# A change to a kernel

A Trainium2 kernel in raw Bass. Each change is traced through the code before it is run; then its result is given, and at the end why.

## The inputs

The reference program's inputs, by name, type and shape:

~~~text
x: float32 [512, 512]
src: int32 [16384]
dst: int32 [16384]
edge_type_4: int32 [16384]
edge_weight: float32 [16384]
L0_gnn_W: float32 [512, 512]
L0_gnn_b: float32 [512]
L0_gnn_diffusion_weights: float32 [4]
L1_gnn_W_self: float32 [512, 512]
L1_gnn_b_self: float32 [512]
L1_gnn_W_rel: float32 [4, 512, 512]
L1_gnn_b_rel: float32 [4, 512]
L1_gnn_ln1_g: float32 [512]
L1_gnn_ln1_b: float32 [512]
L1_gnn_ln2_g: float32 [512]
L1_gnn_ln2_b: float32 [512]
L1_gnn_W_ffn1: float32 [512, 1024]
L1_gnn_b_ffn1: float32 [1024]
L1_gnn_W_ffn2: float32 [1024, 512]
L1_gnn_b_ffn2: float32 [512]
L2_gnn_weight: float32 [512, 512]
L2_gnn_bias: float32 [512]
L3_gnn_Wl1: float32 [512, 512]
L3_gnn_bl1: float32 [512]
L3_gnn_Wr1: float32 [512, 512]
L3_gnn_Wl2: float32 [512, 512]
L3_gnn_bl2: float32 [512]
L3_gnn_Wr2: float32 [512, 512]
~~~

## The kernel

This version passes the check below. Parts that the changes do not touch are left out, as marked.

~~~python
from contextlib import ExitStack
import concourse.bass as bass
from concourse import mybir
F32 = mybir.dt.float32
F32R = mybir.dt.float32r
BF16 = mybir.dt.bfloat16
F16 = mybir.dt.float16
I32 = mybir.dt.int32
ALU = mybir.AluOpType
ACT = mybir.ActivationFunctionType
AX = mybir.AxisListType
PE, DVE = mybir.EngineType.PE, mybir.EngineType.DVE
P = 128
N = 512
D = 512
E = 16384
R = 4
NT = N // P
KT = D // P
CH = E // P
# ... lines 21 to 38 stand in the diff
    with ExitStack() as keep:
        def sem(name):
# ... lines 41 to 47 stand in the diff
        psum = [keep.enter_context(nc.psum_tensor(f"bank{i}", [P, 512], F32)) for i in range(8)]
        eye = sb("eye", [P, 2 * N - P], F32)
        eps = sb("eps", [P, 1], F32)
        slow_flag = sb("slow_flag", [P, 1], I32)
        def load_flag(engine, kind):
            return engine.to_reg(nc.values_load_multi_w_load_instructions(
                slow_flag[0:1, 0:1], [kind], min_val=0, max_val=1,
                skip_runtime_bounds_check_because="the chip writes 0 or 1")[1][0])
        build_matrices(nc, sem, wall, x, ident, ones, eye, eps, slow_flag, load_flag, psum, x_in, src_in, dst_in, typ_in,
                       wgt_in, w0_in, b0_in)
        run_blocks(nc, sem, wall, x, ident, ones, eye, eps, load_flag, psum, x_in, dw_in, wself_in, bself_in, wrel_in, brel_in,
                   g1_in, be1_in, g2_in, be2_in, wf1_in, bf1_in, wf2_in, bf2_in, w2_in, b2_in,
                   wl1_in, bl1_in, wr1_in, wl2_in, bl2_in, wr2_in, out)
def build_matrices(nc, sem, wall, x, ident, ones, eye, eps, slow_flag, load_flag, psum, x_in, src_in, dst_in, typ_in,
                   wgt_in, w0_in, b0_in):
    with ExitStack() as ctx:
# ... lines 64 to 76 stand in the diff
        viol = sb("viol", [P, 4], F32)
        first_chunk = sb("first_chunk", [P, NW], I32)
        stats = sb("stats0", [P, NT, 6], F32)
        mean_var = sb("mean_var0", [P, NT, 2], F32)
# ... lines 81 to 87 stand in the diff
        h = room[3][:, 0:NT * D].rearrange("p (t n) -> p t n", t=NT)
        taken = [0]
        def small(*shape):
            size = 1
            for n in shape:
                size *= n
            ap = room[1][:, taken[0]:taken[0] + size]
            taken[0] += size
            return ap.rearrange("p (a b) -> p a b", a=shape[0]) if len(shape) == 2 else ap
        e_int = small(3, P).bitcast(I32)
        e_wgt = small(P)
# ... lines 99 to 110 stand in the diff
        const_set, const_ready = sem("const_set"), sem("const_ready")
        iota_ready, eye_set = sem("iota_ready"), sem("eye_set")
        edges_ready, edges_t_ready = sem("edges_ready"), sem("edges_t_ready")
        cmp_ready, cmp_sum_ready, plan_ready = sem("cmp_ready"), sem("cmp_sum_ready"), sem("plan_ready")
# ... lines 115 to 126 stand in the diff
            return nc.values_load_multi_w_load_instructions(
                first_chunk[0:1, bass.ds(i * UNROLL, UNROLL)], [kind], min_val=0, max_val=CH - WC,
                skip_runtime_bounds_check_because="clamped to that on the chip")[1]
        block = ctx.enter_context(nc.Block())
        @block.sync
        def _(sp):
            sp.dma_start(e_int[:, 0, :], dst_in.rearrange(chunked, e=P)).then_inc(dst_loaded, 16)
            sp.wait_ge(next_set, 1)
            sp.dma_start(next_dst_i[0:CH - 1, :], dst_in.rearrange(chunked, e=P)[1:CH, 0:1],
                         allow_slow_non_contiguous=True).then_inc(next_loaded, 16)
            sp.dma_start(x[:], x_in.rearrange("(t p) f -> p t f", p=P)).then_inc(x_loaded, 16)
            sp.dma_start(w0, w0_in.rearrange("(k p) n -> p k n", p=P)).then_inc(w0_loaded, 16)
        @block.gpsimd
# ... lines 140 to 171 stand in the diff
            act.dma_start(e_int[:, 2, :], typ_in.rearrange(chunked, e=P)).then_inc(typ_loaded, 16)
            act.dma_start(e_wgt, wgt_in.rearrange(chunked, e=P)).then_inc(wgt_loaded, 16)
            act.wait_ge(const_ready, 4)
            for t in range(NT):
                act.wait_ge(var_ready, t + 1)
# ... lines 177 to 182 left out
            for t in range(NT):
                act.wait_ge(t_ready, t + 1)
                act.activation(h_t[:, :, t * P:(t + 1) * P], t_bank[t % 2][:].rearrange("p (k n) -> p k n", k=KT),
                               ACT.Copy).then_inc(t_out, 1)
            act.wait_ge(plan_ready, 2)
# ... lines 188 to 213 stand in the diff
            def link(ins):
                links[0] += 1
                ins.then_inc(chain_sem, 1)
                dve.wait_ge(chain_sem, links[0])
            dve.wait_ge(dst_loaded, 16)
            dve.tensor_copy(e_f32[:, 0, :], e_int[:, 0, :]).then_inc(edges_ready, 1)
            dve.wait_ge(src_loaded, 16)
            dve.tensor_copy(e_f32[:, 1, :], e_int[:, 1, :]).then_inc(edges_ready, 1)
            dve.wait_ge(typ_loaded, 16)
            dve.scalar_tensor_tensor(e_f32[:, 2, :], e_int[:, 2, :], float(N), e_int[:, 0, :], ALU.mult, ALU.add)\
                .then_inc(edges_ready, 1)
            dve.wait_ge(edges_ready, 1)
            dve.wait_ge(const_ready, 3)
            dve.tensor_scalar(chunk_cmp[:, 0, :], win_lo[:], e_f32[:, 0, P - 1:P], None, ALU.is_gt).then_inc(cmp_ready, 1)
            link(dve.tensor_scalar(span[:, 0, :], win_lo[:], float(WD), None, ALU.add))
            dve.tensor_scalar(chunk_cmp[:, 1, :], span[:, 0, :], e_f32[:, 0, 0:1], None, ALU.is_gt).then_inc(cmp_ready, 1)
            dve.wait_ge(next_loaded, 16)
            link(dve.tensor_copy(next_dst[:], next_dst_i[:]))
            dve.tensor_tensor(viol[:, 1:2], e_f32[:, 0, P - 1:P], next_dst[:], ALU.is_gt).then_inc(cmp_ready, 1)
            link(dve.tensor_tensor(disorder[:, 0:P - 1], e_f32[:, 0, 0:P - 1], e_f32[:, 0, 1:P], ALU.is_gt))
            dve.tensor_reduce(viol[:, 0:1], disorder[:, 0:P - 1], AX.X, ALU.add).then_inc(cmp_ready, 1)
            dve.wait_ge(x_loaded, 16)
            for t in range(NT):
                link(dve.bn_stats(stats[:, t, :], x[:, t, :]))
                dve.bn_aggr(mean_var[:, t, :], stats[:, t, :]).then_inc(var_ready, 1)
            dve.wait_ge(std_ready, NT)
            link(dve.reciprocal(rstd[:], std[:]))
# ... lines 241 to 249 stand in the diff
            link(dve.tensor_copy(part_b[:, 1, :], rest[:, 0, :]))
            link(dve.tensor_tensor(rest[:, 1, :], rest[:, 0, :], part_b[:, 1, :], ALU.subtract))
            link(dve.tensor_copy(part_b[:, 2, :], rest[:, 1, :]))
            link(dve.tensor_copy(parts[:].rearrange("p c v -> p v c"), part_b))
# ... lines 254 to 293 stand in the diff
                for m in range(NT):
# ... lines 295 to 306 stand in the diff
                dve.memset(slow_src, 0.0).then_inc(slow_free, 1)
                with dve.Fori(0, R) as r:
                    with dve.Fori(0, CH) as c:
# ... lines 310 to 327 stand in the diff
            pe.wait_ge(edges_ready, 2)
            pe.transpose(edge_bank[:, 0:P], e_f32[:, 1, :], ident[:]).then_inc(edges_t_ready, 1)
            pe.wait_ge(edges_ready, 3)
            pe.transpose(edge_bank[:, P:2 * P], e_f32[:, 2, :], ident[:]).then_inc(edges_t_ready, 1)
# ... lines 332 to 337 stand in the diff
                .then_inc(cmp_sum_ready, 1)
            for t in range(NT):
                pe.wait_ge(h_ready, t + 1)
                if t >= 2:
                    pe.wait_ge(t_out, t - 1)
                for k in range(KT):
                    ins = pe.transpose(t_bank[t % 2][:, k * P:(k + 1) * P], h[:, t, k * P:(k + 1) * P], ident[:])
                ins.then_inc(t_ready, 1)
            pe.wait_ge(w0_loaded, 16)
            for m in range(NT):
                pe.wait_ge(t_out, m + 1)
                for k in range(KT):
                    ins = pe.matmul(proj_bank[m][:], h_t[:, k, m * P:(m + 1) * P], w0[:, k, :],
                                    start=(k == 0), stop=(k == KT - 1))
                ins.then_inc(proj_ready, 1)
            pe.wait_ge(plan_ready, 2)
            slow = load_flag(pe, PE)
# ... lines 355 to 396 stand in the diff
                for t in range(NT):
                    pe.matmul(psum[NT + t][:], zeros[:, 0:P], zeros, start=True, stop=False)
                with pe.Fori(0, R) as r:
# ... lines 400 to 410 stand in the diff
                        ins = pe.matmul(psum[t][:], zeros[:, 0:P], zeros, start=False, stop=True)
                    ins.then_inc(slow_sum, 1)
                    pe.wait_ge(slow_out, r * NT + NT)
                for t in range(NT):
                    ins = pe.matmul(psum[NT + t][:], zeros[:, 0:P], zeros, start=False, stop=True)
                ins.then_inc(slow_cnt, 1)
# ... lines 417 to 422 left out
def run_blocks(nc, sem, wall, x, ident, ones, eye, eps, load_flag, psum, x_in, dw_in, wself_in, bself_in, wrel_in, brel_in,
               g1_in, be1_in, g2_in, be2_in, wf1_in, bf1_in, wf2_in, bf2_in, w2_in, b2_in,
               wl1_in, bl1_in, wr1_in, wl2_in, bl2_in, wr2_in, out):
    with ExitStack() as ctx:
        def sb(name, shape, dt):
            return ctx.enter_context(nc.sbuf_tensor(name, shape, dt))
        slots = sb("slots", [P, 8, KT * D], F32)
        def place(n, k=KT):
            return slots[:, n:n + k // KT, :].rearrange("p a (k n) -> p (a k) n", k=KT)
        wself, wrel = place(1), [place(2 + r) for r in range(R)]
        msg = [place(6), place(7), place(0), place(1)]
        wgt_sum = place(7)
        wf1 = slots[:, 2:4, :].rearrange("p a n -> p (a n)").rearrange("p (k n) -> p k n", k=KT)
        wf2 = place(4, GT)
        hid = place(6, GT)
        w2 = place(0)
# ... lines 439 to 446 stand in the diff
        hi = [sb(f"hi{i}", [P, NT, D], F32R) for i in range(2)]
        lo = [sb(f"lo{i}", [P, NT, D], F32R) for i in range(2)]
        cnt_r = sb("cnt_r", [P, NT, N], F32R)
        both_ways = sb("both_ways", [P, 2, N], F32)
        bias = sb("bias", [P, 6 + R, D], F32)
        bself, g1, be1, g2, be2, bf2 = (bias[:, i, :] for i in range(6))
        brel = [bias[:, 6 + r, :] for r in range(R)]
# ... lines 454 to 469 left out
        inv_cnt = sb("inv_cnt", [P, N], F32)
# ... lines 471 to 473 left out
        wrel_loaded = [sem(f"wrel{r}_loaded") for r in range(R)]
# ... lines 475 to 477 left out
        cnt_r_ready = sem("cnt_r_ready")
        wgt_add, self_biased, ffn_biased, ln2_biased = sem("wgt_add"), sem("self_biased"), sem("ffn_biased"), sem("ln2_biased")
# ... lines 480 to 502 left out
        main, t_bank, cnt_bank, misc_bank = psum[0:4], psum[4:6], psum[6], psum[7]
        hop_bank = [None, psum[0:4], psum[4:8], psum[0:4]]
# ... lines 505 to 510 left out
        def _(sp):
            sp.dma_start(dw[:], row(dw_in)).then_inc(dw_loaded, 16)
            sp.dma_start(wself, tiled(wself_in)).then_inc(wself_loaded, 16)
            for to, of in ((bself, bself_in), (g1, g1_in), (be1, be1_in), (g2, g2_in), (be2, be2_in), (bf2, bf2_in)):
                sp.dma_start(to, row(of)).then_inc(rows_loaded, 16)
            for r in range(R):
# ... lines 517 to 522 left out
            for r in range(R):
                sp.dma_start(wrel[r], tiled(wrel_in[r])).then_inc(wrel_loaded[r], 16)
            sp.wait_ge(msg_ready, R * NT)
# ... lines 526 to 538 left out
            sp.wait_ge(out_stored, 16 * NT)
        @block.gpsimd
        def _(pool):
            for t in range(NT):
# ... lines 543 to 553 stand in the diff
                pool.tensor_tensor(h[:, t, :], h[:, t, :], bself, ALU.add).then_inc(self_biased, 1)
                pool.wait_ge(h_ready[TO_REL], t + 1)
                pool.tensor_tensor(x[:, t, :], x[:, t, :], be2, ALU.add).then_inc(ln2_biased, 1)
            pool.wait_ge(msg_out, R * NT)
            for to, of in ((b2, b2_in), (bl1, bl1_in), (bl2, bl2_in)):
                pool.dma_start(to, row(of)).then_inc(late_rows_loaded, 16)
            for t in range(NT):
                pool.wait_ge(t_ready, use_of(H_FFN, t) + 1)
                pool.tensor_tensor(h[:, t, :], h[:, t, :], bf2, ALU.add).then_inc(ffn_biased, 1)
            pool.wait_ge(late_rows_loaded, 16 * 3)
            for t in range(NT):
                pool.wait_ge(h_ready[TO_GCN], t + 1)
                pool.tensor_tensor(x[:, t, :], x[:, t, :], b2, ALU.add).then_inc(gcn_biased, 1)
            for t in range(NT):
                pool.wait_ge(h_ready[TO_SAGE], t + 1)
                pool.wait_ge(split_hi[0], t + 1)
                pool.tensor_tensor(x[:, t, :], x[:, t, :], bl2, ALU.add).then_inc(sage_biased, 1)
        @block.scalar
        def _(act):
# ... lines 573 to 579 left out
            def empty(use, to):
                act.wait_ge(t_ready, use + 1)
                act.activation(to, t_bank[use % 2][:].rearrange("p (a n) -> p a n", n=to.shape[-1]) if len(to.shape) == 3
                               else t_bank[use % 2][:], ACT.Copy).then_inc(t_out, 1)
# ... lines 584 to 587 left out
            for m in range(NT):
                act.activation(hi[0][:, m, :], x[:, m, :], ACT.Copy).then_inc(hi_ready, 1)
            act.wait_ge(inv_row_ready, 1)
            for i in range(1, HOPS):
                for m in range(NT):
                    act.wait_ge(hop_ready, (i - 1) * NT + m + 1)
                    act.activation(hi[i % 2][:, m, :], hop_bank[i][m][:], ACT.Copy, scale=inv_row[:, m:m + 1])\
# ... lines 595 to 612 left out
            for g in range(GT):
                act.wait_ge(up_ready, g + 1)
                act.activation(hid[:, g, :], main[g % 4][:], ACT.Gelu, bias=bf1[:, g:g + 1]).then_inc(up_out, 1)
# ... lines 616 to 623 left out
            for m in range(NT):
                act.wait_ge(sup_ready, m + 1)
                act.activation(hi[0][:, m, :], main[m][:], ACT.Copy, scale=inv_root[:, m:m + 1]).then_inc(sup_hi, 1)
# ... lines 627 to 648 left out
        def _(dve):
            links = [0]
            def link(ins):
                links[0] += 1
                ins.then_inc(chain_sem, 1)
                dve.wait_ge(chain_sem, links[0])
            def moments(n, t, rows):
                link(dve.bn_stats(stats[:, t, :], rows))
                dve.bn_aggr(mean_var[:, t, :], stats[:, t, :]).then_inc(var_ready[n], 1)
            def inverse_std(n, t):
                dve.wait_ge(std_ready[n], t + 1)
                link(dve.reciprocal(rstd[:, t:t + 1], std[:, t:t + 1]))
            def scale_and_shift(n, t):
                inverse_std(n, t)
                dve.tensor_scalar(shift[:, t:t + 1], mean_var[:, t, 0:1], rstd[:, t:t + 1], -1.0, ALU.mult, ALU.mult)\
                    .then_inc(shift_ready[n], 1)
            def affine_norm(n, t, rows, gain, plus, to):
                inverse_std(n, t)
                link(dve.scalar_tensor_tensor(rows, rows, mean_var[:, t, 0:1], gain, ALU.subtract, ALU.mult))
                return dve.scalar_tensor_tensor(to, rows, rstd[:, t:t + 1], plus, ALU.mult, ALU.add)
            def eye_of(t):
                return eye[:, N - P - t * P:2 * N - P - t * P]
            for t in range(NT):
                dve.wait_ge(cnt_t_ready, t + 1)
                half = misc_bank if t % 2 else cnt_bank
                link(dve.tensor_tensor(both_ways[:, t % 2, :], half[:], count[t], ALU.add))
                dve.scalar_tensor_tensor(adj[:, t, :], both_ways[:, t % 2, :], 0.0, eye_of(t), ALU.is_gt, ALU.add,
# ... lines 676 to 683 left out
            for m in range(NT):
                dve.tensor_scalar(h[:, m, :], x[:, m, :], dw[:, 0:1], None, ALU.mult).then_inc(acc_ready, 1)
            for i in range(1, HOPS + 1):
                for m in range(NT):
                    rows = hop_bank[i][m]
                    if i < HOPS:
                        dve.wait_ge(hi_ready, i * NT + m + 1)
                        dve.scalar_tensor_tensor(lo[i % 2][:, m, :], rows[:], inv_row[:, m:m + 1],
                                                 hi[i % 2][:, m, :].bitcast(F32), ALU.mult, ALU.subtract).then_inc(lo_ready, 1)
# ... lines 693 to 706 left out
            for m in range(NT):
                dve.wait_ge(self_ready, m + 1)
                dve.wait_ge(self_biased, m + 1)
                dve.tensor_tensor(h[:, m, :], main[m][:], h[:, m, :], ALU.add).then_inc(self_out, 1)
# ... lines 711 to 713 left out
            dve.tensor_scalar(out_deg[:], out_deg[:], 1.0, None, ALU.add).then_inc(deg_ready, 1)
            dve.wait_ge(rel_rows_loaded, 16 * R)
            for r in range(R):
                for m in range(NT):
                    dve.wait_ge(msg_ready, r * NT + m + 1)
                    dve.tensor_tensor(msg[r][:, m, :], main[m][:], brel[r], ALU.add).then_inc(msg_out, 1)
# ... lines 720 to 730 left out
            for m in range(NT):
                dve.wait_ge(down_ready, m + 1)
                dve.wait_ge(ffn_biased, m + 1)
                dve.tensor_tensor(h[:, m, :], main[m][:], h[:, m, :], ALU.add).then_inc(down_out, 1)
# ... lines 735 to 740 left out
            def gcn_adjacency(t):
                dve.wait_ge(cnt_t_ready, NT + t + 1)
                half = misc_bank if t % 2 else cnt_bank
                dve.scalar_tensor_tensor(adj[:, t, :], half[:], 0.0, eye_of(t), ALU.is_gt, ALU.add).then_inc(cnt_t_out, 1)
            dve.wait_ge(inv_root_ready, 1)
            for half in range(2):
                pair = (2 * half, 2 * half + 1)
                for t in pair:
                    gcn_adjacency(t)
                for m in pair:
                    dve.wait_ge(sup_hi, m + 1)
                    dve.scalar_tensor_tensor(lo[0][:, m, :], main[m][:], inv_root[:, m:m + 1], hi[0][:, m, :].bitcast(F32),
                                             ALU.mult, ALU.subtract).then_inc(sup_out, 1)
            def split_rows(layer, t, ready):
                dve.wait_ge(ready, t + 1)
                dve.wait_ge(split_hi[layer], t + 1)
                dve.tensor_tensor(lo[1 - layer][:, t, :], h[:, t, :], hi[1 - layer][:, t, :].bitcast(F32), ALU.subtract)\
                    .then_inc(split_ready[layer], 1)
            for m in range(NT):
                dve.wait_ge(gcn_ready, m + 1)
                dve.wait_ge(gcn_biased, m + 1)
                dve.scalar_tensor_tensor(x[:, m, :], main[m][:], inv_root[:, m:m + 1], x[:, m, :], ALU.mult, ALU.add)\
# ... lines 763 to 770 left out
            link(dve.tensor_scalar(inv_cnt[:], cnt_bank[:], 1.0, None, ALU.max))
            link(dve.reciprocal(inv_cnt[:], inv_cnt[:]))
            for layer in range(2):
                for k in range(KT):
                    dve.wait_ge(mean_ready[layer], k + 1)
                    dve.tensor_tensor(agg_t[layer][:, k, :], main[k][:], inv_cnt[:], ALU.mult).then_inc(mean_out[layer], 1)
                for m in range(NT):
                    dve.wait_ge(sage_ready[layer], m + 1)
                    if layer == 0:
                        dve.wait_ge(late_rows_loaded, 16 * 3)
                        dve.tensor_tensor(h[:, m, :], main[m][:], bl1, ALU.add).then_inc(sage_out[0], 1)
                        if m > 0:
                            split_rows(1, m - 1, relu_ready)
                    else:
                        dve.wait_ge(sage_biased, m + 1)
                        dve.tensor_tensor(x[:, m, :], main[m][:], x[:, m, :], ALU.add).then_inc(sage_out[1], 1)
# ... lines 787 to 789 left out
        def _(pe):
            slow = load_flag(pe, PE)
            def fill(use, blocks):
                if use >= 2:
                    pe.wait_ge(t_out, use - 1)
                for i, b in enumerate(blocks):
                    ins = pe.transpose(t_bank[use % 2][:, i * P:(i + 1) * P], b, ident[:])
                ins.then_inc(t_ready, 1)
            def fill_h(what, t, ready):
                pe.wait_ge(ready, t + 1)
                fill(use_of(what, t), [h[:, t, k * P:(k + 1) * P] for k in range(KT)])
            def fill_sage(what, q, k):
                pe.wait_ge(sage_loaded[q], 16)
                fill(use_of(what, k), [sage_raw[q][:, o, k * P:(k + 1) * P] for o in range(KT)])
            def transposed(what, t):
                pe.wait_ge(t_out, use_of(what, t) + 1)
            def product(bank, pairs, start=True, stop=True):
                for i, (left, right) in enumerate(pairs):
                    ins = pe.matmul(bank, left, right, start=start and i == 0, stop=stop and i == len(pairs) - 1)
                return ins
            def tile(t):
                return slice(t * P, (t + 1) * P)
            def rows_by(weight, m):
                return [(h_t[:, k, tile(m)], weight[:, k, :]) for k in range(KT)]
            def transpose_counts(base, tiles):
                for t in tiles:
                    n = base + t
# ... lines 817 to 819 left out
                    for s in range(NT):
                        ins = pe.transpose(bank[:, tile(s)], count[s][:, tile(t)], ident[:])
                    ins.then_inc(cnt_t_ready, 1)
# ... lines 823 to 845 left out
            pe.wait_ge(wgt_add, R - 1)
            pe.wait_ge(acc_ready, (HOPS - 1 + 1) * NT)
            for m in range(NT):
                ins = product(cnt_bank[:, m:m + 1], [(wgt_sum[:, s, tile(m)], ones[:, 0:1]) for s in range(NT)])
            ins.then_inc(wgt_deg_ready, 1)
            pe.wait_ge(wself_loaded, 16)
            fill_h(H_REL, 0, h_ready[TO_REL])
            for m in range(NT):
# ... lines 854 to 857 left out
                product(main[m][:], rows_by(wself, m)).then_inc(self_ready, 1)
            for r in range(R):
                pe.wait_ge(wrel_loaded[r], 16)
                for m in range(NT):
# ... lines 862 to 864 left out
                        pe.wait_ge(msg_out, (r - 1) * NT + m + 1)
                    product(main[m][:], rows_by(wrel[r], m)).then_inc(msg_ready, 1)
            for m in range(NT):
                for r in range(R):
# ... lines 869 to 875 stand in the diff
                    fill_h(H_FFN, m - 1, h_ready[MID])
            pe.wait_ge(wf1_loaded, 16)
            def up(g, nodes):
                return product(main[g % 4][:, nodes], [(wf1[:, k, tile(g)], h_t[:, k, nodes]) for k in range(KT)])
            transposed(H_FFN, NT - 2)
            for g in range(4):
                pe.wait_ge(agg_out, g + 1)
                up(g, slice(0, N - P))
# ... lines 884 to 886 left out
            for g in range(4):
                up(g, slice(N - P, N)).then_inc(up_ready, 1)
            for g in range(4, GT):
                pe.wait_ge(up_out, g - 3)
                up(g, slice(0, N)).then_inc(up_ready, 1)
            pe.wait_ge(wf2_loaded, 16)
            for m in range(NT):
                for g in range(GT):
# ... lines 895 to 898 left out
                    ins = pe.matmul(main[m][:], hid[:, g, tile(m)], wf2[:, g, :], start=(g == 0), stop=(g == GT - 1))
                ins.then_inc(down_ready, 1)
# ... lines 901 to 906 left out
            for m in range(NT):
                transposed(H_GCN, m)
                pe.wait_ge(down_out, m + 1)
                product(main[m][:], rows_by(w2, m)).then_inc(sup_ready, 1)
# ... lines 911 to 918 left out
            for m in range(NT):
                pairs = [(adj[:, s, tile(m)], part[0][:, s, :]) for part in (hi, lo) for s in range(NT)]
                product(main[m][:], pairs).then_inc(gcn_ready, 1)
# ... lines 922 to 924 left out
            product(cnt_bank[:], [(ones[:], count[s]) for s in range(NT)]).then_inc(cnt_ready, 1)
            def means(layer, exact):
                def rows_ready(s):
                    pe.wait_ge(split_ready[layer], s + 1)
                def pairs_of(k, s):
                    if exact:
                        return [(part[1 - layer][:, s, tile(k)], cnt_r[:, s, :]) for part in (hi, lo)]
                    return [(h[:, s, tile(k)], count[s])]
# ... lines 933 to 938 left out
                sums_over_nodes(main, pairs_of, rows_ready, mean_ready[layer], between)
            for layer in range(2):
                what = (H_SAGE1, H_SAGE2)[layer]
                if layer == 0:
# ... lines 943 to 945 left out
                    pe.wait_ge(cnt_r_ready, 1)
                else:
                    pe.wait_ge(sage_out[0], NT)
                with pe.If_eq(slow, 0):
                    means(layer, True)
                with pe.If_ne(slow, 0):
                    means(layer, False)
                wl, wr = 2 * layer, 2 * layer + 1
                for m in range(NT):
                    transposed(what, m)
                    pe.wait_ge(mean_out[layer], m + 1)
                    product(main[m][:], [(h_t[:, k, tile(m)], sage(wr, k)) for k in range(KT)], stop=False)
                    if m == 0:
                        pe.wait_ge(mean_out[layer], KT)
                    product(main[m][:], [(agg_t[layer][:, k, tile(m)], sage(wl, k)) for k in range(KT)], start=False)\
# ... lines 961 to 963 left out
_INS = ['x', 'src', 'dst', 'edge_type_4', 'edge_weight', 'L0_gnn_W', 'L0_gnn_b', 'L0_gnn_diffusion_weights',
# ... lines 965 to 967 left out
def kernel(**inputs):
# ... lines 969 to 978 left out
    args.append(nc.dram_tensor("out", (N, D), F32, kind="ExternalOutput").ap())
# ... lines 980 to 982 left out
~~~

## The check

Each version is built for the chip and then run in the instruction-level simulator with its race detector on. The run must end, and the outputs must be finite and agree with the reference within bounds. A version can fail by a data race, a semaphore race, a deadlock, NaN or inf, wrong values, a read of memory that it has not written, or a refusal by the build. The simulator fills memory that was never written with NaN and refuses most reads of bytes that still belong to an earlier tile.

## Change 1, to the kernel above

~~~diff
--- before.py
+++ after.py
@@ -21,18 +21,21 @@
 WD = 8
 NW = N // WD
 WC = 4
-V = 4
+V = 3
 WK = R * WD
+WM = V * WK + WD
 OUT_R = R + 1
 GROUP = 4
 UNROLL = 2 * GROUP
 RING = UNROLL
-HOT_WIN = CH // WC
+LEAD = CH // 4
+PACE = CH // NW
+HOT_WIN = (CH - LEAD) // PACE
 F1 = 2 * D
 GT = F1 // P
 EPS = 1e-5
 HOPS = 3
-assert N == D and V * WK == P and HOT_WIN % UNROLL == 0 and NW > HOT_WIN and E % P == 0
+assert N == D and WM <= P and HOT_WIN % UNROLL == 0 and NW > HOT_WIN and E % P == 0
 def gnn_program(nc, x_in, src_in, dst_in, typ_in, wgt_in, w0_in, b0_in, dw_in, wself_in, bself_in, wrel_in, brel_in,
                 g1_in, be1_in, g2_in, be2_in, wf1_in, bf1_in, wf2_in, bf2_in, w2_in, b2_in,
                 wl1_in, bl1_in, wr1_in, wl2_in, bl2_in, wr2_in, out):
@@ -41,7 +44,7 @@
             return keep.enter_context(nc.semaphore(name))
         def sb(name, shape, dt):
             return keep.enter_context(nc.sbuf_tensor(name, shape, dt))
-        wall = sb("wall", [P, NT, OUT_R, N], F32)
+        wall = sb("wall", [P, OUT_R, NT, N], F32)
         x = sb("x", [P, NT, D], F32)
         ident = sb("ident", [P, P], F32)
         ones = sb("ones", [P, P], F32)
@@ -64,13 +67,14 @@
         def sb(name, shape, dt):
             return ctx.enter_context(nc.sbuf_tensor(name, shape, dt))
         src_hot = sb("src_hot", [P, CH, N], BF16)
-        win = sb("win", [P, RING, WC, V, WK], BF16)
+        win = sb("win", [P, RING, WC, WM], BF16)
+        key_hot = sb("key_hot", [P, RING, WC, WK], BF16)
         z_sb = sb("z_sb", [P, GROUP, N], F32)
         key_iota = sb("key_iota", [P, R, N], F16)
         key_t = sb("key_t", [P, CH], F32)
         src_t = sb("src_t", [P, CH], F32)
-        parts = sb("parts", [P, CH, V - 1], F32)
-        fold = sb("fold", [P, OUT_R, WD], F32)
+        dst_t = sb("dst_t", [P, CH], F32)
+        parts = sb("parts", [P, CH, V], F32)
         win_lo = sb("win_lo", [P, NW], F32)
         next_dst_i = sb("next_dst_i", [P, 1], I32)
         next_dst = sb("next_dst", [P, 1], F32)
@@ -81,7 +85,8 @@
         std = sb("std0", [P, NT], F32)
         rstd = sb("rstd0", [P, NT], F32)
         shift = sb("shift0", [P, NT], F32)
-        room = [wall[:, t, :, :].rearrange("p r n -> p (r n)") for t in range(NT)]
+        whole = wall[:].rearrange("p r t n -> p (r t n)")
+        room = [whole[:, i * OUT_R * N:(i + 1) * OUT_R * N] for i in range(NT)]
         key_iota_i = room[0][:, 0:R * N].bitcast(I32)
         h_t = room[0][:, 0:KT * N].rearrange("p (k n) -> p k n", k=KT)
         w0 = room[2][:, 0:KT * D].rearrange("p (k n) -> p k n", k=KT)
@@ -99,12 +104,12 @@
         e_f32 = small(3, P)
         wgt_t = small(CH)
         rest = small(2, CH)
-        part_b = small(V - 1, CH // 2).bitcast(BF16)
+        part_b = small(V, CH // 2).bitcast(BF16)
         chunk_cmp = small(2, NW)
         disorder = small(P)
         span = small(3, NW)
         b0 = small(D)
-        slow_src, slow_key, zeros = src_hot[:, 0, :], src_hot[:, 1:1 + V, :], src_hot[:, 1 + V, :]
+        slow_src, slow_key, zeros = src_hot[:, 0, :], src_hot[:, 1:2 + V, :], src_hot[:, 2 + V, :]
         dst_loaded, src_loaded, typ_loaded, wgt_loaded = (sem(f"{n}_loaded") for n in ("dst", "src", "typ", "wgt"))
         x_loaded, w0_loaded, b0_loaded = sem("x_loaded"), sem("w0_loaded"), sem("b0_loaded")
         next_set, next_loaded = sem("next_set"), sem("next_loaded")
@@ -115,12 +120,14 @@
         chain_sem = sem("build_chain")
         var_ready, std_ready, shift_ready, h_ready = sem("var0_ready"), sem("std0_ready"), sem("shift0_ready"), sem("h0_ready")
         t_ready, t_out, proj_ready, proj_out = sem("h0_t_ready"), sem("h0_t_out"), sem("proj_ready"), sem("proj_out")
-        hot_ready, win_hot, win_ready = sem("hot_ready"), sem("win_hot"), sem("win_ready")
-        z_ready, z_copied, folded, side_free = sem("z_ready"), sem("z_copied"), sem("folded"), sem("side_free")
+        hot_ready, key_hot_ready, dst_hot_ready, win_ready = (
+            sem("hot_ready"), sem("key_hot_ready"), sem("dst_hot_ready"), sem("win_ready"))
+        z_ready, z_copied, z_t_ready, summed, counted = (
+            sem("z_ready"), sem("z_copied"), sem("z_t_ready"), sem("summed"), sem("counted"))
         slow_free, slow_ready, slow_sum, slow_out = sem("slow_free"), sem("slow_ready"), sem("slow_sum"), sem("slow_out")
         slow_cnt, slow_cnt_out, slow_zero = sem("slow_cnt"), sem("slow_cnt_out"), sem("slow_zero")
         z_bank = proj_bank = psum[0:4]
-        out_bank = [psum[4:6], psum[6:8]]
+        z_t_bank = psum[4:8]
         t_bank, edge_bank, cmp_bank = psum[4:6], psum[6], psum[7]
         chunked = "(c e) -> c e"
         def load_starts(kind, i):
@@ -140,32 +147,36 @@
         def _(pool):
             pool.memset(next_dst_i[:], N).then_inc(next_set, 1)
             pool.memset(ident[:], 0.0).then_inc(const_set, 1)
-            pool.memset(fold[:], 0.0).then_inc(const_set, 1)
             pool.memset(ones[:], 1.0).then_inc(const_ready, 1)
             pool.memset(eps[:], EPS).then_inc(const_ready, 1)
             pool.iota(win_lo[:], pattern=[[WD, NW]], base=0, channel_multiplier=0,
                       allow_small_or_imprecise_dtypes=True).then_inc(const_ready, 1)
-            pool.wait_ge(const_set, 2)
+            pool.wait_ge(const_set, 1)
             pool.affine_select(out=ident[:], in_=ident[:], compare_op=ALU.not_equal, fill=1.0, base=0,
                                pattern=[[-1, P]], channel_multiplier=1).then_inc(const_ready, 1)
             pool.iota(key_iota_i, pattern=[[1, R * N]], base=0, channel_multiplier=0).then_inc(iota_ready, 1)
             pool.wait_ge(iota_ready, 1)
             pool.tensor_copy(key_iota[:].rearrange("p r n -> p (r n)"), key_iota_i).then_inc(iota_ready, 1)
-            for v in range(V - 1):
-                last = pool.affine_select(out=fold[:, 0:R, :], in_=fold[:, 0:R, :], compare_op=ALU.not_equal, fill=1.0,
-                                          base=-WK * v, pattern=[[-WD, R], [-1, WD]], channel_multiplier=1)
-                last.then_inc(const_set, 1)
-                pool.wait_ge(const_set, 3 + v)
-            for r in range(R):
-                last = pool.affine_select(out=fold[:, R, :], in_=fold[:, R, :], compare_op=ALU.not_equal, fill=1.0,
-                                          base=-WK * (V - 1) - WD * r, pattern=[[-1, WD]], channel_multiplier=1)
-                last.then_inc(const_set, 1)
-                pool.wait_ge(const_set, 2 + V + r)
             pool.dma_start(b0, b0_in.partition_broadcast(P)).then_inc(b0_loaded, 16)
             pool.memset(eye[:], 0.0).then_inc(eye_set, 1)
             pool.wait_ge(eye_set, 1)
             pool.affine_select(out=eye[:], in_=eye[:], compare_op=ALU.not_equal, fill=1.0, base=N - P,
                                pattern=[[-1, 2 * N - P]], channel_multiplier=1).then_inc(eye_set, 1)
+            pool.wait_ge(plan_ready, 2)
+            slow = load_flag(pool, mybir.EngineType.Pool)
+            def weigh(i):
+                starts = load_starts(mybir.EngineType.Pool, i)
+                for j in range(UNROLL):
+                    pool.wait_ge(key_hot_ready, i * UNROLL + j + 1)
+                    pool.wait_ge(dst_hot_ready, i * UNROLL + j + 1)
+                    hot = key_hot[:, j, :, :].unsqueeze(2).broadcast_to([P, WC, V, WK])
+                    wgt = parts[:, bass.ds(starts[j], WC), :].unsqueeze(3).broadcast_to([P, WC, V, WK])
+                    pool.tensor_tensor(win[:, j, :, 0:V * WK].rearrange("p c (v k) -> p c v k", v=V), hot, wgt, ALU.mult)\
+                        .then_inc(win_ready, 1)
+            with pool.If_eq(slow, 0):
+                weigh(0)
+                with pool.Fori(1, NW // UNROLL) as i:
+                    weigh(i)
         @block.scalar
         def _(act):
             act.dma_start(e_int[:, 1, :], src_in.rearrange(chunked, e=P)).then_inc(src_loaded, 16)
@@ -188,26 +199,25 @@
             slow = load_flag(act, mybir.EngineType.Activation)
             def copy_group(first, i, side):
                 for k in range(GROUP):
-                    j = side * GROUP + k
-                    act.wait_ge(z_ready, i * UNROLL + j + 1)
+                    w = i * UNROLL + side * GROUP + k
+                    act.wait_ge(z_ready, w + 1)
                     if not (first and side == 0):
-                        act.wait_ge(folded, i * UNROLL + j - GROUP + 1)
-                    act.activation(z_sb[:, k, :], z_bank[k][:], ACT.Copy).then_inc(z_copied, 1)
-                if not (first and side == 0):
-                    copy_out(i * UNROLL + (side - 1) * GROUP, 1 - side)
-            def copy_out(w0, side):
-                act.wait_ge(folded, w0 + GROUP)
-                for half in range(2):
-                    got = out_bank[side][half][:, 0:2 * OUT_R * GROUP * WD].rearrange("p (t r d) -> p t r d", t=2, r=OUT_R)
-                    act.activation(wall[:, 2 * half:2 * half + 2, :, bass.ds(w0 * WD, GROUP * WD)], got, ACT.Copy)\
-                        .then_inc(side_free, 1)
+                        act.wait_ge(z_t_ready, w - GROUP + 1)
+                    act.activation(z_sb[0:WM, k, :], z_bank[k][0:WM, :], ACT.Copy).then_inc(z_copied, 1)
+                    if not (first and side == 0):
+                        copy_counts(w - GROUP, k)
+            def copy_counts(w, k):
+                act.wait_ge(z_t_ready, w + 1)
+                got = z_t_bank[k][:, NT * V * WK:NT * WM].rearrange("p (t d) -> p t d", t=NT)
+                act.activation(wall[:, R, :, bass.ds(w * WD, WD)], got, ACT.Copy).then_inc(counted, 1)
             with act.If_eq(slow, 0):
                 for side in range(2):
                     copy_group(True, 0, side)
                 with act.Fori(1, NW // UNROLL) as i:
                     for side in range(2):
                         copy_group(False, i, side)
-                copy_out(NW - GROUP, 1)
+                for k in range(GROUP):
+                    copy_counts(NW - GROUP + k, k)
         @block.vector
         def _(dve):
             links = [0]
@@ -241,9 +251,10 @@
             for t in range(NT):
                 dve.tensor_scalar(shift[:, t:t + 1], mean_var[:, t, 0:1], rstd[:, t:t + 1], -1.0, ALU.mult, ALU.mult)\
                     .then_inc(shift_ready, 1)
-            dve.wait_ge(edges_t_ready, 3)
+            dve.wait_ge(edges_t_ready, 4)
             dve.tensor_copy(src_t[:], edge_bank[:, 0:P]).then_inc(edges_ready, 1)
             dve.tensor_copy(key_t[:], edge_bank[:, P:2 * P]).then_inc(edges_ready, 1)
+            dve.tensor_copy(dst_t[:], edge_bank[:, 3 * P:4 * P]).then_inc(edges_ready, 1)
             link(dve.tensor_copy(wgt_t, edge_bank[:, 2 * P:3 * P]))
             link(dve.tensor_copy(part_b[:, 0, :], wgt_t))
             link(dve.tensor_tensor(rest[:, 0, :], wgt_t, part_b[:, 0, :], ALU.subtract))
@@ -254,40 +265,49 @@
             dve.wait_ge(cmp_sum_ready, 1)
             link(dve.tensor_scalar(span[:, 0, :], cmp_bank[:, 0:NW], float(CH - WC), None, ALU.min))
             dve.tensor_copy(first_chunk[:], span[:, 0, :]).then_inc(plan_ready, 1)
+            link(dve.scalar_tensor_tensor(span[:, 2, :], win_lo[:], -float(PACE) / WD, span[:, 0, :], ALU.mult, ALU.add))
             link(dve.tensor_tensor(span[:, 1, :], cmp_bank[:, NW:2 * NW], span[:, 0, :], ALU.subtract))
-            link(dve.tensor_scalar(span[:, 2, :], span[:, 1, :], float(WC), None, ALU.is_gt))
+            link(dve.scalar_tensor_tensor(span[:, 2, :], span[:, 2, :], float(LEAD + PACE - 2 * WC), span[:, 1, :],
+                                          ALU.subtract, ALU.max))
+            link(dve.tensor_scalar(span[:, 2, :], span[:, 2, :], float(WC), None, ALU.is_gt))
             link(dve.tensor_reduce(viol[:, 2:3], span[:, 2, :], AX.X, ALU.add))
-            dve.tensor_copy(viol[:, 3:4], cmp_bank[:, 2 * NW:2 * NW + 1]).then_inc(side_free, 1)
-            dve.wait_ge(side_free, 1)
+            link(dve.tensor_copy(viol[:, 3:4], cmp_bank[:, 2 * NW:2 * NW + 1]))
             link(dve.tensor_tensor(span[:, 1, 0:1], viol[:, 2:3], viol[:, 3:4], ALU.add))
             dve.tensor_scalar(slow_flag[:], span[:, 1, 0:1], 0.0, None, ALU.is_gt).then_inc(plan_ready, 1)
             dve.wait_ge(plan_ready, 2)
             slow = load_flag(dve, DVE)
             dve.wait_ge(iota_ready, 2)
-            dve.wait_ge(edges_ready, 5)
+            dve.wait_ge(edges_ready, 6)
+            def source_hot(n):
+                dve.tensor_scalar(src_hot[:, bass.ds(n, 1), :].squeeze(1), key_iota[:, 0, :], src_t[:, bass.ds(n, 1)], None,
+                                  ALU.is_equal).then_inc(hot_ready, 1)
             def windows(first, i, side, starts, with_hots):
-                mine = range(side * GROUP, (side + 1) * GROUP)
-                for j in mine:
+                for j in range(side * GROUP, (side + 1) * GROUP):
+                    w = i * UNROLL + j
                     if with_hots:
-                        for c in range(WC):
-                            n = (i * UNROLL + j) * WC + c
-                            dve.tensor_scalar(src_hot[:, bass.ds(n, 1), :].squeeze(1), key_iota[:, 0, :],
-                                              src_t[:, bass.ds(n, 1)], None, ALU.is_equal).then_inc(hot_ready, 1)
+                        for c in range(PACE):
+                            source_hot(w * PACE + LEAD + c)
                     if not first:
-                        dve.wait_ge(z_ready, i * UNROLL + j - RING + 1)
-                    key = key_t[:, bass.ds(starts[j], WC)].unsqueeze(2).unsqueeze(3).broadcast_to([P, WC, R, WD])
-                    want = key_iota[:, :, bass.ds((i * UNROLL + j) * WD, WD)].unsqueeze(1).broadcast_to([P, WC, R, WD])
-                    dve.tensor_tensor(win[:, j, :, V - 1, :].rearrange("p c (r d) -> p c r d", r=R),
-                                      key, want, ALU.is_equal).then_inc(win_hot, 1)
-                for j in mine:
-                    dve.wait_ge(win_hot, i * UNROLL + j + 1)
-                    hot = win[:, j, :, V - 1, :].unsqueeze(2).broadcast_to([P, WC, V - 1, WK])
-                    wgt = parts[:, bass.ds(starts[j], WC), :].unsqueeze(3).broadcast_to([P, WC, V - 1, WK])
-                    dve.tensor_tensor(win[:, j, :, 0:V - 1, :], hot, wgt, ALU.mult).then_inc(win_ready, 1)
-            def pass_of_windows(first, i, with_hots):
+                        dve.wait_ge(z_ready, w - RING + 1)
+                    here = bass.ds(starts[j], WC)
+                    key = key_t[:, here].unsqueeze(2).unsqueeze(3).broadcast_to([P, WC, R, WD])
+                    want = key_iota[:, :, bass.ds(w * WD, WD)].unsqueeze(1).broadcast_to([P, WC, R, WD])
+                    dve.tensor_tensor(key_hot[:, j, :, :].rearrange("p c (r d) -> p c r d", r=R), key, want, ALU.is_equal)\
+                        .then_inc(key_hot_ready, 1)
+                    dst = dst_t[:, here].unsqueeze(2).broadcast_to([P, WC, WD])
+                    want = key_iota[:, 0, bass.ds(w * WD, WD)].unsqueeze(1).broadcast_to([P, WC, WD])
+                    dve.tensor_tensor(win[:, j, :, V * WK:WM], dst, want, ALU.is_equal).then_inc(dst_hot_ready, 1)
+            def sum_parts(w0):
+                for k in range(GROUP):
+                    dve.wait_ge(z_t_ready, w0 + k + 1)
+                    got = z_t_bank[k][:, 0:NT * V * WK].rearrange("p (v r d) -> p r d v", v=V, d=WD)
+                    dve.tensor_reduce(wall[:, 0:R, :, bass.ds((w0 + k) * WD, WD)].rearrange("p r t d -> p (r t) d"),
+                                      got, AX.X, ALU.add).then_inc(summed, 1)
+            def pass_of_windows(i, with_hots):
                 starts = load_starts(DVE, i)
                 for side in range(2):
-                    windows(first, i, side, starts, with_hots)
+                    sum_parts(i * UNROLL + (side - 3) * GROUP)
+                    windows(False, i, side, starts, with_hots)
             def projection():
                 dve.wait_ge(b0_loaded, 16)
                 dve.wait_ge(h_ready, NT)
@@ -295,12 +315,22 @@
                     dve.wait_ge(proj_ready, m + 1)
                     dve.tensor_tensor(x[:, m, :], proj_bank[m][:], b0, ALU.add).then_inc(proj_out, 1)
             with dve.If_eq(slow, 0):
-                pass_of_windows(True, 0, True)
+                for c in range(LEAD):
+                    source_hot(c)
+                starts = load_starts(DVE, 0)
+                for side in range(2):
+                    windows(True, 0, side, starts, True)
                 projection()
-                with dve.Fori(1, HOT_WIN // UNROLL) as i:
-                    pass_of_windows(False, i, True)
+                starts = load_starts(DVE, 1)
+                windows(False, 1, 0, starts, True)
+                sum_parts(0)
+                windows(False, 1, 1, starts, True)
+                with dve.Fori(2, HOT_WIN // UNROLL) as i:
+                    pass_of_windows(i, True)
                 with dve.Fori(HOT_WIN // UNROLL, NW // UNROLL) as i:
-                    pass_of_windows(False, i, False)
+                    pass_of_windows(i, False)
+                for w0 in range(NW - 3 * GROUP, NW, GROUP):
+                    sum_parts(w0)
             with dve.If_ne(slow, 0):
                 projection()
                 dve.memset(zeros, 0.0).then_inc(slow_zero, 1)
@@ -310,18 +340,18 @@
                         dve.wait_ge(slow_free, r * CH + c + 1)
                         dve.tensor_scalar(slow_src, key_iota[:, 0, :], src_t[:, bass.ds(c, 1)], None, ALU.is_equal)\
                             .then_inc(slow_ready, 1)
-                        for v in range(V - 1):
+                        for v in range(V):
                             dve.tensor_scalar(slow_key[:, v, :], key_iota[:, bass.ds(r, 1), :].squeeze(1),
                                               key_t[:, bass.ds(c, 1)], parts[:, bass.ds(c, 1), v], ALU.is_equal, ALU.mult)\
                                 .then_inc(slow_ready, 1)
-                        dve.tensor_scalar(slow_key[:, V - 1, :], key_iota[:, bass.ds(r, 1), :].squeeze(1),
+                        dve.tensor_scalar(slow_key[:, V, :], key_iota[:, bass.ds(r, 1), :].squeeze(1),
                                           key_t[:, bass.ds(c, 1)], None, ALU.is_equal).then_inc(slow_ready, 1)
                     dve.wait_ge(slow_sum, r + 1)
                     for t in range(NT):
-                        dve.tensor_copy(wall[:, t, bass.ds(r, 1), :].squeeze(1), psum[t][:]).then_inc(slow_out, 1)
+                        dve.tensor_copy(wall[:, bass.ds(r, 1), t, :].squeeze(1), psum[t][:]).then_inc(slow_out, 1)
                 dve.wait_ge(slow_cnt, 1)
                 for t in range(NT):
-                    dve.tensor_copy(wall[:, t, R, :], psum[NT + t][:]).then_inc(slow_cnt_out, 1)
+                    dve.tensor_copy(wall[:, R, t, :], psum[NT + t][:]).then_inc(slow_cnt_out, 1)
         @block.tensor
         def _(pe):
             pe.wait_ge(const_ready, 4)
@@ -332,6 +362,7 @@
             pe.wait_ge(wgt_loaded, 16)
             pe.transpose(edge_bank[:, 2 * P:3 * P], e_wgt, ident[:]).then_inc(edges_t_ready, 1)
             pe.wait_ge(cmp_ready, 4)
+            pe.transpose(edge_bank[:, 3 * P:4 * P], e_f32[:, 0, :], ident[:]).then_inc(edges_t_ready, 1)
             pe.matmul(cmp_bank[:, 0:2 * NW], ones[:], chunk_cmp.rearrange("p a w -> p (a w)"), start=True, stop=True)
             pe.matmul(cmp_bank[:, 2 * NW:2 * NW + 1], ones[:], viol[:, 0:1], start=False, stop=False, skip_group_check=True)
             pe.matmul(cmp_bank[:, 2 * NW:2 * NW + 1], ones[:], viol[:, 1:2], start=False, stop=True, skip_group_check=True)\
@@ -355,42 +386,43 @@
             def sum_group(first, i, side, starts, with_hots):
                 for k in range(GROUP):
                     j = side * GROUP + k
-                    pe.wait_ge(win_ready, i * UNROLL + j + 1)
+                    w = i * UNROLL + j
+                    pe.wait_ge(win_ready, w + 1)
                     if with_hots:
-                        pe.wait_ge(hot_ready, (i * UNROLL + j + 1) * WC)
+                        pe.wait_ge(hot_ready, w * PACE + LEAD + PACE)
                     if first and side == 0:
                         pe.wait_ge(proj_out, k + 1)
                     else:
-                        pe.wait_ge(z_copied, i * UNROLL + j - GROUP + 1)
+                        pe.wait_ge(z_copied, w - GROUP + 1)
                     for c in range(WC):
-                        ins = pe.matmul(z_bank[k][:], win[:, j, c, :, :].rearrange("p v k -> p (v k)"),
+                        ins = pe.matmul(z_bank[k][0:WM, :], win[:, j, c, :],
                                         src_hot[:, bass.ds(starts[j] + c, 1), :].squeeze(1), start=(c == 0), stop=(c == WC - 1))
                     ins.then_inc(z_ready, 1)
-            def fold_group(first, w0, side, freed):
-                if not first:
-                    pe.wait_ge(side_free, freed)
+            def transpose_group(first, w0):
                 for k in range(GROUP):
                     pe.wait_ge(z_copied, w0 + k + 1)
+                    if not first:
+                        pe.wait_ge(summed, w0 + k - GROUP + 1)
+                        pe.wait_ge(counted, w0 + k - GROUP + 1)
+                    blocks = z_t_bank[k][:, 0:NT * WM].rearrange("p (b t d) -> p b t d", t=NT, d=WD)
                     for t in range(NT):
-                        col = (t % 2) * OUT_R * GROUP * WD
-                        to = out_bank[side][t // 2][:, col:col + OUT_R * GROUP * WD]
-                        to = to.rearrange("p (r w d) -> p r w d", r=OUT_R, w=GROUP)
-                        ins = pe.matmul(to[:, :, k, :], z_sb[:, k, t * P:(t + 1) * P], fold[:], start=True, stop=True)
-                    ins.then_inc(folded, 1)
-            def pass_of_windows(first, i, with_hots):
+                        ins = pe.transpose(blocks[:, :, t, :], z_sb[0:WM, k, t * P:(t + 1) * P], ident[0:WM, 0:WM])
+                    ins.then_inc(z_t_ready, 1)
+            def pass_of_windows(i, with_hots):
                 starts = load_starts(PE, i)
                 for side in range(2):
-                    sum_group(first, i, side, starts, with_hots)
-                    if not (first and side == 0):
-                        fold_group(first, i * UNROLL + (side - 1) * GROUP, 1 - side, 1 + (2 * i + side - 2) * 2)
+                    sum_group(False, i, side, starts, with_hots)
+                    transpose_group(False, i * UNROLL + (side - 1) * GROUP)
             with pe.If_eq(slow, 0):
-                pe.wait_ge(const_set, 2 + V - 1 + R)
-                pass_of_windows(True, 0, True)
+                starts = load_starts(PE, 0)
+                sum_group(True, 0, 0, starts, True)
+                sum_group(True, 0, 1, starts, True)
+                transpose_group(True, 0)
                 with pe.Fori(1, HOT_WIN // UNROLL) as i:
-                    pass_of_windows(False, i, True)
+                    pass_of_windows(i, True)
                 with pe.Fori(HOT_WIN // UNROLL, NW // UNROLL) as i:
-                    pass_of_windows(False, i, False)
-                fold_group(False, NW - GROUP, 1, 1 + 2 * (NW // GROUP - 2))
+                    pass_of_windows(i, False)
+                transpose_group(False, NW - GROUP)
             with pe.If_ne(slow, 0):
                 pe.wait_ge(proj_out, NT)
                 pe.wait_ge(slow_zero, 1)
@@ -400,11 +432,11 @@
                     for t in range(NT):
                         pe.matmul(psum[t][:], zeros[:, 0:P], zeros, start=True, stop=False)
                     with pe.Fori(0, CH) as c:
-                        pe.wait_ge(slow_ready, (r * CH + c + 1) * (V + 1))
+                        pe.wait_ge(slow_ready, (r * CH + c + 1) * (V + 2))
                         for t in range(NT):
-                            for v in range(V - 1):
+                            for v in range(V):
                                 pe.matmul(psum[t][:], slow_src[:, t * P:(t + 1) * P], slow_key[:, v, :], start=False, stop=False)
-                            ins = pe.matmul(psum[NT + t][:], slow_src[:, t * P:(t + 1) * P], slow_key[:, V - 1, :],
+                            ins = pe.matmul(psum[NT + t][:], slow_src[:, t * P:(t + 1) * P], slow_key[:, V, :],
                                             start=False, stop=False)
                         ins.then_inc(slow_free, 1)
                     for t in range(NT):
@@ -439,8 +471,8 @@
         sage_raw = [place(1), place(2), place(3), place(4)]
         agg_t = [place(6), place(7)]
         def sage(q, k):
-            return wall[:, k, q, :]
-        count = [wall[:, t, R, :] for t in range(NT)]
+            return wall[:, q, k, :]
+        count = [wall[:, R, t, :] for t in range(NT)]
         h = sb("h", [P, NT, D], F32)
         h_t = sb("h_t", [P, KT, N], F32)
         adj = sb("adj", [P, NT, N], F32R)
@@ -543,11 +575,11 @@
                 pool.wait_ge(hi_ready, t + 1)
                 pool.tensor_tensor(lo[0][:, t, :], x[:, t, :], hi[0][:, t, :].bitcast(F32), ALU.subtract)\
                     .then_inc(lo_ready, 1)
-            pool.tensor_tensor(wgt_sum, wall[:, :, 0, :], wall[:, :, 1, :], ALU.add).then_inc(wgt_add, 1)
+            pool.tensor_tensor(wgt_sum, wall[:, 0, :, :], wall[:, 1, :, :], ALU.add).then_inc(wgt_add, 1)
             for r in range(2, R):
                 pool.wait_ge(wgt_add, r - 1)
-                pool.tensor_tensor(wgt_sum, wgt_sum, wall[:, :, r, :], ALU.add).then_inc(wgt_add, 1)
-            pool.tensor_copy(cnt_r[:], wall[:, :, R, :]).then_inc(cnt_r_ready, 1)
+                pool.tensor_tensor(wgt_sum, wgt_sum, wall[:, r, :, :], ALU.add).then_inc(wgt_add, 1)
+            pool.tensor_copy(cnt_r[:], wall[:, R, :, :]).then_inc(cnt_r_ready, 1)
             pool.wait_ge(rows_loaded, 16 * 6)
             for t in range(NT):
                 pool.wait_ge(t_ready, use_of(H_REL, t) + 1)
@@ -869,7 +901,7 @@
                     for s in range(NT):
                         if m == 0:
                             pe.wait_ge(msg_out, max(r * NT + s, (R - 1) * NT) + 1)
-                        ins = pe.matmul(main[m][:], wall[:, s, r, tile(m)], msg[r][:, s, :],
+                        ins = pe.matmul(main[m][:], wall[:, r, s, tile(m)], msg[r][:, s, :],
                                         start=(r == 0 and s == 0), stop=(r == R - 1 and s == NT - 1))
                 ins.then_inc(agg_ready, 1)
                 if m > 0:
~~~

### Trace

1. Hunks in order.
- Constants: V=3, WK=32, WM=3*32+8=104, LEAD=32, PACE=2, HOT_WIN=48. The assert holds: 104<=128, 48%8==0, 64>48.
- `wall` becomes [P, R+1, NT, N].
- `win` becomes [P,8,4,104]; `key_hot` and `dst_t` are new; `fold` goes.
- `room` is cut from `whole`; `part_b` and `slow_key` are rewritten for the new V and keep their sizes.
- Semaphores `key_hot_ready`, `dst_hot_ready`, `z_t_ready`, `summed`, `counted` replace `win_hot`, `folded`, `side_free`. `z_t_bank` is psum[4:8].
- Pool loses the fold selects and gains `weigh`. ACT gains `copy_counts`.
- DVE gains `dst_t`, a plan term, `source_hot` and `sum_parts`. PE gains a fourth edge transpose and `transpose_group`.
- The slow path and `run_blocks` are reindexed.

2. Space. Kept: 40960+8192+512+512+3584+8=53768. Build: src_hot 131072, win 6656, key_hot 2048, z_sb 8192, key_iota 4096, key_t/src_t/dst_t 1536, parts 1536, win_lo 256, first_chunk 256, stats and small ones about 200. The sum is about 209616 bytes against about 212,800. Padding eight tiny tensors to 32 bytes adds about 176. It fits.

3. Do the rooms alias as before? `whole[:, i*2560:(i+1)*2560]` has the same bytes as the old `wall[:, t]`. `small` uses 384+128+384+128+256+192+128+128+192+512=2432 of 2560.

4. Early writes to `wall`. DVE's first `sum_parts(0)` covers offsets in rooms 0 to 3; ACT's counts land at 8192 and up, over `h` (7680..9727). Both wait on `z_t_ready`. PE's transposes follow `sum_group(True, 0, 0,...)`, which waited `proj_out` 1..4, and PE's reads of `h`, `h_t` and `w0` precede `proj_ready`. The last `b0` read is counted in `proj_out` 4. Ordered.

5. Edge transposes. Increments of `edges_t_ready` are src, key, wgt, dst, and DVE waits for 4. The fourth sits behind `cmp_ready` 4, whose increments DVE issues earlier, so no cycle. Columns 384:512 fit the bank. `edges_ready` reaches 3+3=6, which DVE waits for before using `dst_t`.

6. Plan arithmetic. `span[2]` = first-2w; minus 26, compared with >4, so slow when first>2w+30. PE reads up to chunk first+3<=2w+33. Hots ready at window w number 2w+34, indices to 2w+33. Exact fit. At w=47 the wait is 94+34=128, all hots; for w>=48 first<=124. Each dependent step is linked, and the removed `side_free` wait is replaced by a `link`.

7. Win ring. Window w=8: DVE waits `z_ready` 1 and writes key_hot slot 0 and win columns 96:104. `z_ready` 1 implies PE waited `win_ready` 1, so Pool finished reading key_hot slot 0. Pool waits both `key_hot_ready` 9 and `dst_hot_ready` 9 before multiplying. PE waits only `win_ready`; is the DVE part covered? Yes, through Pool's `dst_hot_ready` wait. `parts` was finished by a linked copy before any key_hot increment.

8. Pool legality. `win`, `key_hot` and `parts` are all SBUF; three free dimensions, as in the multiply DVE ran. Consecutive Pool multiplies do not read each other's output, so the Q7 ordering hazard does not arise. The ident select still waits `const_set` 1, its memset being the only increment.

9. Geometry of the transposes. `z_t_bank[k][:, 0:416]` gives b=13, t=4, d=8. Input z_sb[0:104, 128 columns] yields 128 partitions by 104 columns, placed at b*32+t*8+d, with b=v*4+r and b=12 for counts. `sum_parts` reads column v*128+(r*4+t)*8+d, shape [P,16,8,3], and reduces v; output "(r t)" merges since r steps 4*512 and t steps 512. Counts are 384:416 as (t d). Both match. Only z_sb partitions 0:104 are written and read. Each transpose into the bank may clear accumulate bits, but nothing accumulates there.

10. Progress. PE: sum 0-3, sum 4-7, transpose 0-3, sum 8-11, transpose 4-7 (summed 1..4, counted 1..4), sum 12-15, transpose 8-11.
DVE: windows 0-7, projection, windows 8-11 (`z_ready` 1..4), sum_parts(0), windows 12-15 (`z_ready` 5..8), sum_parts(4), windows 16-19.
ACT: z 0-3, then z 4 (`z_t_ready` 1), counts 0, and so on. sum_parts(0) needs transposes 0-3, which need only windows up to 7. sum_parts(4) needs sum 8-11, already fed. Middle trip i=4, side 0: sum_parts(20) before windows 32-35; PE transposes 20-23 after sum 24-27, whose windows are earlier. No cycle.

11. Last trips. DVE's i=7 does sum_parts(44) and (48), then 52, 56, 60. PE's i=7 side 1 transposes 56-59 (summed 53..56), and the final group 60-63 waits summed and counted 57..60. ACT reaches counted 60 inside window 63's turn, then the tail gives 64. Complete.

12. Does z_t_bank reuse race? PE overwrites bank k only after both `summed` and `counted` for w-4. The first use overlaps t_bank, edge_bank and cmp_bank, all drained before the `t_out` and `proj_out` waits.

13. Concurrent readers of z_t_bank[k]. DVE's `tensor_reduce` and ACT's counts copy both start on `z_t_ready` w+1, and nothing orders them. The Trainium skill's PSUM page says that two engines touching one bank and quadrant collide, reads against reads included, with wrong data on hardware. The columns are disjoint, but that does not help on silicon. In the check, neither access writes PSUM; whether its detector counts two reads as a conflict is not shown. This stays open and is the main risk.

14. Slow path. `slow_key` has 4 rows and `zeros` is row 5. DVE increments 1+3+1=5=V+2 per chunk. Correct.

15. `run_blocks`. `wall[:, r, s, tile(m)]`, `count`, `wgt_sum` and `cnt_r` read (t n) for one r, matching the new order. `sage(q,k)=wall[:, q, k, :]` changes layout; its loading lines are left out. They use the name or an unseen slice and cannot be judged.

16. Weighing. Counts, bytes, slots and ends all agree. The riskiest access is the ACT and DVE pair of reads in z_t_bank[k], unordered with each other, though PE's `summed` and `counted` waits close every write against them. A detector of conflicting writes would be silent. The forecast is a pass, with a PSUM bank conflict as the chief alternative.

Verdict before the run: it passes the check (chance of passing: 66 in 100).

### Result

The version failed with a data race.

~~~text
PsumBankConflict: PSUM bank conflict (core 0): Activation READ(bank4) and the earlier DVE READ(bank4) both use PSUM bank 4, partitions 0-31, and nothing orders them: the earlier instruction is DVE instruction #128 and engine Activation is only synchronized with DVE instructions through #111.
Prior Instruction I-789 : DVE TensorReduce wait:S[z_t_ready]>=1 out=[dt.float32@wall_set:[[10240, 128], [512, 16], [1, 8]]] in=[dt.float32@bank4_set:[[512, 128], [1, 128], [128, 3]]] op=AluOpType.add axis=AxisListType.X  update:S[summed]++1
Current Instruction I-340 : ACT Activation wait:S[z_t_ready]>=1 out=[dt.float32@wall_set+8192:[[10240, 128], [512, 4], [1, 8]]] in=[dt.float32@bank4_set+384:[[512, 128], [1, 32]], 0, 1, 0] func=ActivationFunctionType.Copy  update:S[counted]++1
~~~

## Trying a fix

Step 13 found it. Bank4 is `z_t_bank[0]`: DVE #128 (I-789) is the `tensor_reduce`, and Activation's I-340 is the `copy_counts` read, synchronized only through #111. A wait on `summed` w + 1 in `copy_counts` orders every such pair, tail included.

~~~diff
--- before.py
+++ after.py
@@ -209,4 +209,5 @@
             def copy_counts(w, k):
                 act.wait_ge(z_t_ready, w + 1)
+                act.wait_ge(summed, w + 1)
                 got = z_t_bank[k][:, NT * V * WK:NT * WM].rearrange("p (t d) -> p t d", t=NT)
                 act.activation(wall[:, R, :, bass.ds(w * WD, WD)], got, ACT.Copy).then_inc(counted, 1)
~~~

`summed` w + 1 follows the DVE read of the same bank, and PE still waits for both readers before overwriting it. The new risk is a cycle: `sum_parts(w)` follows windows through w + 11, which need `z_ready` only through w + 4; its transposes follow sums through w + 7, needing z copies through w + 3. ACT counts w after copying w + 4, so none closes. A fault hidden by this first stop, perhaps in left-out lines, remains possible. Chance of passing: 83 in 100.

The patched version passed the check.

The run confirms that ordering ACT's read after DVE's clears the conflict and that no deadlock follows in the simulator; the patched version was not run on a chip. The patch cures the fault. It gives up the overlap of the two reads, and ACT's later z copies now queue behind DVE's sums. The `z_t_ready` wait in `copy_counts` became redundant. Letting `sum_parts` wait for `counted` would also order the pair.

## Why change 1 failed

The deciding rule is on the Trainium skill's PSUM page: two engines on one bank × quadrant collide, reads against reads included. In the starting kernel, `out_bank` was written by PE and emptied by ACT alone, so no second reader needed ordering.

A chip would be harmed when the reads overlap: the same page records `PSUM_COLLISION`, status 1004 and wrong data for ScalarE and VectorE reads of one bank, disjoint columns included. This kernel on a chip: not run.

The trace in hindsight. Step 13 found the exact pair and then failed to draw the conclusion. It cited the rule and left the matter open because "neither access writes PSUM". It allowed, without support, that the detector might not count two reads. The check names a data race among the failures without limiting it to conflicts with a write, and the skill's rule makes no exception for two reads.

The printed lines were enough: `act.wait_ge(z_t_ready, w + 1)` and `dve.wait_ge(z_t_ready, w0 + k + 1)` share one trigger, and `copy_counts` had no wait on `summed`. Step 12 asked only about PE's reuse of the bank. PE's waits on `summed` and `counted` order the next write after both reads, not one read after the other.

Step 16 repeated the error by offering those PE waits as the closing line and by expecting a detector of conflicting writes to be silent. The plan bound in step 6, the transpose columns in step 9 and the last-trip counts in step 11 hold on recount, and the patched version keeps them.

To carry over. When a change gives one bank × quadrant of PSUM a second reading engine, check that semaphore waits order the two reads against each other, directly or through other engines: disjoint columns, and a later writer that waits for both, do not order them.
